# A change to a kernel

A Trainium2 kernel in raw Bass. Each change is traced through the code before it is run; then its result is given, and at the end why.

## The inputs

From the reference program:

~~~python
kernel_name = 'mk_seq_preln_d1_jaxref_r8_c82277'
_drawn_inputs = setup_inputs
def setup_inputs(seed: int=0):
    np.random.seed(seed)
    _w = jnp.asarray
    def _L0_attn_setup():
        import jax, jax.numpy as jnp
        import numpy as np
        D_ATT_IN = 128
        NUM_HEADS = 16
        D_Q = 64
        D_V = 64
        D_MODEL = 128
        def _trunc_normal(key, shape, std):
            return jax.random.truncated_normal(key, -3.0, 3.0, shape, dtype=jnp.float32) * std
        key = jax.random.key(seed)
        k_x, k_q, k_k, k_v, k_o = jax.random.split(key, 5)
        def init_w(k, out_f, in_f):
            s = np.sqrt(2.0 / (in_f + out_f))
            return _trunc_normal(k, (out_f, in_f), s)
        return {'in_features': jax.random.normal(k_x, (4, 256, D_ATT_IN), dtype=jnp.float32), 'w_q': init_w(k_q, NUM_HEADS * D_Q, D_ATT_IN), 'w_k': init_w(k_k, NUM_HEADS * D_Q, D_ATT_IN), 'w_v': init_w(k_v, NUM_HEADS * D_V, D_ATT_IN), 'w_o': init_w(k_o, D_MODEL, NUM_HEADS * D_V)}
    _L0_attn_in = _L0_attn_setup()
    def _L0_ffn_setup():
        import jax, jax.numpy as jnp
        import numpy as np
        E, K, D, H = (8, 2, 128, 256)
        B, S = (1, 128)
        def _grouped_swiglu(x_sorted, counts, w1, w2, w3):
            if hasattr(jax.lax, 'ragged_dot'):
                gs = counts.astype(jnp.int32)
                h = jax.nn.silu(jax.lax.ragged_dot(x_sorted, w1, gs)) * jax.lax.ragged_dot(x_sorted, w3, gs)
                return jax.lax.ragged_dot(h, w2, gs)
            pos = jnp.arange(x_sorted.shape[0])
            eid = jnp.searchsorted(jnp.cumsum(counts), pos, side='right')
            out = jnp.zeros((x_sorted.shape[0], w2.shape[-1]), x_sorted.dtype)
            for e in range(w1.shape[0]):
                xm = jnp.where((eid == e)[:, None], x_sorted, 0.0)
                he = jax.nn.silu(xm @ w1[e]) * (xm @ w3[e])
                out = out + he @ w2[e]
            return out
        key = jax.random.key(seed)
        k0, k1, k2, k3, k4 = jax.random.split(key, 5)
        sD = 1.0 / np.sqrt(D)
        sH = 1.0 / np.sqrt(H)
        return {'hidden_states': jax.random.normal(k0, (B, S, D), jnp.float32), 'gate_w': jax.random.normal(k1, (E, D), jnp.float32) * sD, 'w1': jax.random.normal(k2, (E, D, H), jnp.float32) * sD, 'w2': jax.random.normal(k3, (E, H, D), jnp.float32) * sH, 'w3': jax.random.normal(k4, (E, D, H), jnp.float32) * sD}
    _L0_ffn_in = _L0_ffn_setup()
    _d = {'L0_attn_in_features': _L0_attn_in['in_features'], 'L0_attn_w_q': _L0_attn_in['w_q'], 'L0_attn_w_k': _L0_attn_in['w_k'], 'L0_attn_w_v': _L0_attn_in['w_v'], 'L0_attn_w_o': _L0_attn_in['w_o'], 'L0_ffn_gate_w': _L0_ffn_in['gate_w'], 'L0_ffn_w1': _L0_ffn_in['w1'], 'L0_ffn_w2': _L0_ffn_in['w2'], 'L0_ffn_w3': _L0_ffn_in['w3']}
    _x0 = _d['L0_attn_in_features']
    _d['L0_attn_in_features'] = jax.random.normal(jax.random.fold_in(jax.random.key(seed), 1), (4, 1024, 128), dtype=_x0.dtype)
    del _x0
    return _d
def setup_inputs(seed=0):
    import zlib
    import numpy as np
    out = dict(_drawn_inputs(seed))
    spreads = {}
    factors = {}
    for name, (base, spread) in spreads.items():
        noise = np.random.default_rng([zlib.crc32(name.encode()), seed]).standard_normal(out[name].shape)
        drawn = base * np.exp(spread * noise) if base else spread * noise
        out[name] = jnp.asarray(drawn.astype(out[name].dtype))
    for name, factor in factors.items():
        out[name] = (out[name] * factor).astype(out[name].dtype)
    return out
~~~

## The kernel

This version passes the check below. Parts that the changes do not touch are left out, as marked.

~~~python
from contextlib import ExitStack
import numpy as np
import concourse.bass as bass
from concourse import mybir
P = 128
B, S, D = 4, 1024, 128
E, H, K = 8, 256, 2
F_ATT = 1024
EPS = 1e-5
N_TOK = B * S
QT = S // P
PAIR = 2
NU = PAIR * QT
N_TILES = B * QT
FC = F_ATT // P
GROUPS = [(a, 4) for a in range(0, N_TILES, 4)]
MOST = max(n for _, n in GROUPS)
NG = len(GROUPS)
HEAD, NEXT = 2, 4
ROWS_RING = 16
GROUPS_OF = {a + n: gr for gr, (a, n) in enumerate(GROUPS) for n in range(GROUPS[gr][1])}
ROW = D + 4
VG = D + E
COL_DEST, COL_W = D, D + 1
STRETCH = N_TOK + P
LANES = 8
OUT_LANES = 2 * LANES
MOST_TILES = (K * N_TOK + E * (P - 1)) // P
NT = -(-MOST_TILES // LANES) * LANES
SPARE = NT - K * N_TOK // P
HALF = 4
ROWS_HALF = K * P * sum(n for _, n in GROUPS[:HALF + 1])
# ... lines 33 to 41 stand in the diff
YB_ROWS = K * N_TOK + (E + SPARE) * P
MASK = -3.0e38
IN_RANGE = "counts add up to K * N_TOK, and the expert number of a list entry is clamped to E - 1"
WIDE = H // P * D
SET = 2 * H
LIST0 = 4
RING, AHEAD = 4, 3
# ... lines 49 to 56 stand in the diff
def pieces(c):
    a, apart = CHUNKS[c]
# ... lines 59 to 65 stand in the diff
def build(nc, x, w_q, w_k, w_v, w_o, gate_w, w1, w2, w3, out):
    f32, bf16 = mybir.dt.float32, mybir.dt.bfloat16
    i32, u32 = mybir.dt.int32, mybir.dt.uint32
    ALU, ACT, AX = mybir.AluOpType, mybir.ActivationFunctionType, mybir.AxisListType
    ds = bass.ds
    xs = nc.dram_tensor("expert_rows", (XS_ROWS, ROW), f32, kind="Internal").ap()
    yb = nc.dram_tensor("choice_rows", (YB_ROWS, D), f32, kind="Internal").ap()
    ctx = ExitStack()
    with ctx:
        def sb(name, shape, dt=f32):
            return ctx.enter_context(nc.sbuf_tensor(name, shape, dt))
        def pb(name):
            return ctx.enter_context(nc.psum_tensor(name, [P, 512], f32))
        def sem(name):
            return ctx.enter_context(nc.semaphore(name))
# ... lines 81 to 85 left out
        A_sb, M_sb = sb("A_sb", [P, P]), sb("M_sb", [P, VG + E])
# ... lines 87 to 89 left out
        identf, identb = sb("identf", [P, P]), sb("identb", [P, P], bf16)
        maskb = sb("maskb", [P, P], bf16)
        before = sb("before", [P, P], bf16)
# ... lines 93 to 95 left out
        stretch0 = sb("stretch0", [P, E])
        dests = sb("dests", [P, B // PAIR, PAIR, QT, K])
        xn = sb("xn", [P, 4, D])
        XX = sb("XX", [P, N_TILES, P])
        TL = sb("TL", [P, N_TILES, P + VG])
        first = N_TILES * (P + VG) - 4 * F_ATT
        assert first >= (NU - TV_LEAD) * (P + VG)
        TLf = TL[:, :, :].rearrange("p t c -> p (t c)")
        wq_sb, wk_sb, wo_sb, wv_sb = (TLf[:, first + n * F_ATT:first + (n + 1) * F_ATT] for n in range(4))
# ... lines 105 to 111 stand in the diff
        ve1, ve2 = sb("ve1", [P, N_TILES]), sb("ve2", [P, N_TILES])
        rstd1, rstd2 = sb("rstd1", [P, N_TILES]), sb("rstd2", [P, N_TILES])
        rows = sb("rows", [P, ROWS_RING, K, ROW])
        top, topi = sb("top", [P, N_TILES, 8]), sb("topi", [P, N_TILES, 8], u32)
        dtop, dlog, elog = (sb(n, [P, N_TILES, 8]) for n in ("dtop", "dlog", "elog"))
        esum, einv = sb("esum", [P, N_TILES]), sb("einv", [P, N_TILES])
        hot = sb("hot", [P, N_TILES, K, E], bf16)
        chosen = sb("chosen", [P, N_TILES, E], bf16)
        newc, seen = sb("newc", [P, NG, E], bf16), sb("seen", [P, NG + 1, E], bf16)
# ... lines 121 to 128 stand in the diff
        new, jump, step = (sb(n, [1, SEG]) for n in ("new", "jump", "step"))
        pad0 = sb("pad0", [1, E], i32)
        iotat = sb("iotat", [1, NT])
        past, pasts = sb("past", [1, NT1 * SEG]), sb("pasts", [1, NT1 * SEG])
        e_of, s_of, i_of, r_of = (sb(n, [1, NT]) for n in ("e_of", "s_of", "i_of", "r_of"))
        row0, wcol = sb("row0", [1, NT], i32), sb("wcol", [1, LIST0 + NT], i32)
        padrows = sb("padrows", [P, E + SPARE, ROW])
        xt = sb("xt", [P, LANES, ROW])
        xT = sb("xT", [P, 2, P])
        sil, g = sb("sil", [P, RING, H]), sb("g", [P, RING, H])
        ysb, ydest = sb("ysb", [P, OUT_LANES, D]), sb("ydest", [P, OUT_LANES], u32)
        yf = XX[:, 0:ZF * K * FIN, :].rearrange("p (z k i) d -> p z k i d", z=ZF, k=K)
        pS = [ctx.enter_context(nc.psum_tensor(f"scores{i}", [P, 1024], f32)) for i in range(2)]
        pT, (pM, pO) = [pb("turned0"), pb("turned1")], [pb("mixed"), pb("weighed")]
        bank = [pS[0][:, 0:512], pS[0][:, 512:], pS[1][:, 0:512], pS[1][:, 512:], *pT, pM, pO]
        x_head, x_next, x_mid, x_tail = sem("x_head"), sem("x_next"), sem("x_mid"), sem("x_tail")
        wqk_lo_in, wqk_hi_in, wv_in, wo_in, gw_in, w_in = sem("wqk_lo_in"), sem("wqk_hi_in"), sem("wv_in"), sem("wo_in"), sem("gw_in"), sem("w_in")
# ... lines 146 to 152 stand in the diff
        bn2_rdy, mv2_rdy, ve2_rdy, rstd2_rdy = sem("bn2_rdy"), sem("mv2_rdy"), sem("ve2_rdy"), sem("rstd2_rdy")
        xn_rdy, xx_mm, xx_ev, tl_mm, tl_ev = sem("xn_rdy"), sem("xx_mm"), sem("xx_ev"), sem("tl_mm"), sem("tl_ev")
        s_mm, max_rdy, p_rdy = sem("s_mm"), sem("max_rdy"), sem("p_rdy")
        pt_mm, pt_ev, pv_mm, rinv_rdy, x1_rdy = sem("pt_mm"), sem("pt_ev"), sem("pv_mm"), sem("rinv_rdy"), sem("x1_rdy")
        x2_rdy, top_rdy, topi_rdy = sem("x2_rdy"), sem("top_rdy"), sem("topi_rdy")
        dlog_rdy, elog_rdy, hot_rdy, chosen_rdy = sem("dlog_rdy"), sem("elog_rdy"), sem("hot_rdy"), sem("chosen_rdy")
        newc_rdy, seen_rdy, rank_mm, place_rdy, picked_rdy = sem("newc_rdy"), sem("seen_rdy"), sem("rank_mm"), sem("place_rdy"), sem("picked_rdy")
        esum_rdy, einv_rdy, row_rdy = sem("esum_rdy"), sem("einv_rdy"), sem("row_rdy")
        scattered = [sem(f"scattered{gr}") for gr in range(NG)]
        held = sem("held")
        listing, list_rdy, pad0_rdy, padded = sem("listing"), sem("list_rdy"), sem("pad0_rdy"), sem("padded")
        xt_in = [sem(f"xt_in{j}") for j in range(LANES)]
        y_out = [sem(f"y_out{q}") for q in range(OUT_LANES)]
        xT_mm, xT_rdy, h_mm, sil_rdy, g_rdy = sem("xT_mm"), sem("xT_rdy"), sem("h_mm"), sem("sil_rdy"), sem("g_rdy")
        Wt_rdy, y_mm, y_rdy = sem("Wt_rdy"), sem("y_mm"), sem("y_rdy")
        yf_in = [sem(f"yf_in{j}") for j in range(ZF)]
        sum0, sum1, out_done = sem("sum0"), sem("sum1"), sem("out_done")
        N_DESTS = 1 + sum(len(pieces(c)) for c in range(FIN, NF))
        N_CONST, N_PADS, M_TILES = 6, 10 + K * N_DESTS, NT // LANES
# ... lines 172 to 178 left out
        def chunks(u):
            return sum(-(-blocks(v) // 4) for v in range(u))
        def token_tile(u):
            return u // NU * NU + (u % PAIR) * QT + u % NU // PAIR
        def group_at(s, lag):
            return next((gr for gr, (a, n) in enumerate(GROUPS) if a + n - 1 + lag == s), None)
# ... lines 185 to 191 left out
        def n_xx(s):
            return sum(has_xx(z) for z in range(-XT_LEAD, s + 1))
        def n_tl(s):
            return sum(has_tl(z) for z in range(-TV_LEAD, s + 1))
        def xx_apart(s):
            return s < N_TILES and (s < 0 or blocks(s) * P <= 512)
        def xx_bank(s):
            return pS[s % 2][:, 512:] if xx_apart(s) else pM[:, :]
        LAST_SLOT = N_TILES - 1 + LANES
        assert PLACE_LAG <= LANES
        FIRST_STORE = N_TILES + 3
        def product_bank(m, j):
            return pO if isinstance(m, int) and m == 0 and j < 2 else bank[6 + j % 2]
        block = ctx.enter_context(nc.Block())
        @block.sync
        def _(sp):
            xv = x.rearrange("b (i p) d -> p b i d", p=P)
            Xv = X[:, :, :].rearrange("p (b i) d -> p b i d", b=B)
            sp.dma_start(wo_sb, w_o).then_inc(wo_in, 16)
            for b in range(PAIR):
                sp.dma_start(Xv[:, b, 0:HEAD, :], xv[:, b, 0:HEAD, :]).then_inc(x_head, 16)
            sp.dma_start(wv_sb, w_v.rearrange("(p c) i -> p c i", p=P)).then_inc(wv_in, 16)
            wqv, wkv = (w.rearrange("(p c) i -> p c i", p=P) for w in (w_q, w_k))
            for c, arrived in ((0, wqk_lo_in), (FC // 2, wqk_hi_in)):
                sp.dma_start(wq_sb[:, c:c + FC // 2, :], wqv[:, c:c + FC // 2, :]).then_inc(arrived, 16)
                sp.dma_start(wk_sb[:, c:c + FC // 2, :], wkv[:, c:c + FC // 2, :]).then_inc(arrived, 16)
            for b in range(PAIR):
                sp.dma_start(Xv[:, b, HEAD:NEXT, :], xv[:, b, HEAD:NEXT, :]).then_inc(x_next, 16)
            for b in range(PAIR):
                sp.dma_start(Xv[:, b, NEXT:QT, :], xv[:, b, NEXT:QT, :]).then_inc(x_mid, 16)
            for b in range(PAIR, B):
                sp.dma_start(Xv[:, b, :, :], xv[:, b, :, :]).then_inc(x_tail, 16)
            for half, w in enumerate((w1, w3)):
                sp.dma_start(We[:, :, half * H:(half + 1) * H], w.rearrange("e p h -> p e h")).then_inc(w_in, 16)
            sp.dma_start(w2_sb[:, :].rearrange("p (e d) -> p e d", d=D),
                         w2.rearrange("e (t p) d -> p (e t) d", p=P)).then_inc(w_in, 16)
            sp.wait_ge(pads_rdy, N_PADS)
            sp.dma_start(xs[E * STRETCH:XS_ROWS, :].rearrange("(j p) c -> p j c", p=P),
                         padrows[:, E:, :]).then_inc(padded, 16)
            def load(m, pads=(), between=False):
                _, firsts = nc.values_load_multi_w_load_instructions(
                    row0[0:1, ds(m * LANES, LANES)], engines=[sp.engine], min_val=0, max_val=XS_ROWS - P,
                    skip_runtime_bounds_check_because=IN_RANGE)
                for j, r in enumerate(firsts):
                    if not isinstance(m, int) or m >= 1:
                        sp.wait_ge(y_rdy, m * LANES + j - LANES + 1)
                    sp.dma_start(xt[:, j, :], xs[ds(r, P), :]).then_inc(xt_in[j], 16)
                    for e in range(j, len(pads), LANES):
                        sp.dma_start(xs[ds(pads[e], P), :], padrows[:, e, :]).then_inc(padded, 16)
                    if between:
                        after_load(m * LANES + j)
            def rows_of(groups):
                for gr in groups:
                    sp.wait_ge(scattered[gr], 16 * K * GROUPS[gr][1])
            rows_of(range(HALF + 1))
            sp.wait_ge(list_rdy, 1)
            load(0)
            with sp.Fori(1, M0 - 1) as m:
                load(m)
            sp.wait_ge(pad0_rdy, 1)
            _, starts = nc.values_load_multi_w_load_instructions(
                pad0[0:1, :], engines=[sp.engine], min_val=0, max_val=XS_ROWS - P,
                skip_runtime_bounds_check_because=IN_RANGE)
            load(M0 - 1, starts)
            rows_of(range(HALF + 1, NG))
            sp.wait_ge(padded, 16 * (E + 1))
            sp.wait_ge(list_rdy, 2)
            yv = yb[0:K * N_TOK, :].rearrange("(k c p i) d -> p k c i d", k=K, c=NF, i=FIN)
            def fetch(c):
                wait(sp, sum1, c - ZF + 1)
                for k in range(K):
                    sp.dma_start(yf[:, c % ZF, k, :, :], yv[:, k, c, :, :]).then_inc(yf_in[c % ZF], 16)
            def write(c):
                sp.wait_ge(sum1, c + 1)
                for n, z in pieces(c):
                    sp.dma_start(ov[:, n:n + z, :], X[:, n:n + z, :]).then_inc(out_done, 16)
            def after_load(t):
                if t == FETCH_AT[0]:
                    for q in range(OUT_LANES):
                        sp.wait_ge(y_out[q], 16 * len(range(q, NT0 + NEAR, OUT_LANES)))
                if t in FETCH_AT:
                    fetch(FETCH_AT.index(t))
                if t in WRITE_AT:
                    write(WRITE_AT.index(t))
            with sp.Fori(M0, FETCH_AT[0] // LANES) as m:
# ... lines 277 to 287 stand in the diff
        def _(pool):
            nc.gpsimd.memset(identf[:, :], 0.0).then_inc(const0, 1)
            pool.wait_ge(const0, 1)
            nc.gpsimd.affine_select(out=identf[:, :], in_=identf[:, :], compare_op=ALU.not_equal, fill=1.0,
                                    base=0, pattern=[[-1, P]], channel_multiplier=1).then_inc(ident_rdy, 1)
            nc.gpsimd.memset(halves[:, :], -0.5).then_inc(consts, 1)
            def rstd_1(u0):
                t = slice(u0, u0 + STAT1_GROUP)
                pool.wait_ge(ve1_rdy, u0 // STAT1_GROUP + 1)
# ... lines 297 to 301 left out
            def pad_constants():
                nc.gpsimd.memset(padrows[:, :, :], 0.0).then_inc(const0, 1)
                pool.wait_ge(const0, 2)
                nc.gpsimd.iota(padrows[:, :, COL_DEST].bitcast(u32), [[P, E + SPARE]], base=K * N_TOK,
                               channel_multiplier=1).then_inc(pads_rdy, 1)
            def mask_constants():
# ... lines 308 to 311 left out
                nc.gpsimd.affine_select(out=maskb[:, :], in_=maskb[:, :], compare_op=ALU.is_ge, fill=MASK,
                                        base=0, pattern=[[-1, P]], channel_multiplier=1).then_inc(consts, 1)
                nc.gpsimd.tensor_copy(identb[:, :], identf[:, :]).then_inc(consts, 1)
                nc.gpsimd.affine_select(out=before[:, :], in_=onesb[:, :], compare_op=ALU.is_gt, fill=0.0,
                                        base=0, pattern=[[1, P]], channel_multiplier=-1).then_inc(consts, 1)
                nc.gpsimd.memset(seen[:, 0, :], 0.0).then_inc(consts, 1)
            def routing_constants():
                for k in range(K):
                    D_ = dests[:, :, :, :, k].rearrange("p a h c -> p (a h c)").bitcast(u32)
                    nc.gpsimd.iota(D_[:, 0:FIN * FIN].rearrange("p (c i) -> p c i", i=FIN), [[FIN * P, FIN], [1, FIN]],
                                   base=k * N_TOK, channel_multiplier=FIN).then_inc(pads_rdy, 1)
                    for c in range(FIN, NF):
                        for h, (n, z) in enumerate(pieces(c)):
                            nc.gpsimd.iota(D_[:, n:n + z], [[1, z]], base=k * N_TOK + c * FIN * P + 2 * h,
                                           channel_multiplier=FIN).then_inc(pads_rdy, 1)
                nc.gpsimd.iota(iota8[:, :], [[1, E]], base=0, channel_multiplier=0,
                               allow_small_or_imprecise_dtypes=True).then_inc(pads_rdy, 1)
                nc.gpsimd.iota(stretch0[:, :], [[STRETCH, E]], base=0, channel_multiplier=0,
                               allow_small_or_imprecise_dtypes=True).then_inc(pads_rdy, 1)
                nc.gpsimd.iota(iotat[:, :], [[1, NT]], base=0, channel_multiplier=0,
                               allow_small_or_imprecise_dtypes=True).then_inc(pads_rdy, 1)
                nc.gpsimd.memset(zeros[:, :], 0.0).then_inc(pads_rdy, 1)
                nc.gpsimd.memset(cum[:, :], 0.0).then_inc(pads_rdy, 1)
                nc.gpsimd.memset(taken[:, :], 0.0).then_inc(pads_rdy, 1)
                nc.gpsimd.memset(base[:, :], 0.0).then_inc(pads_rdy, 1)
                nc.gpsimd.memset(wcol[:, 0:LIST0].bitcast(f32), 0.0).then_inc(pads_rdy, 1)
                nc.gpsimd.memset(rows[:, :, :, D:ROW], 0.0).then_inc(pads_rdy, 1)
            def scatter(gr, u, k):
                if (u, k) == (GROUPS[gr][0], 0):
# ... lines 341 to 344 left out
            def store(r, q):
                pool.wait_ge(y_rdy, r * OUT_LANES + q + 1)
                if not isinstance(r, int):
                    pool.sem_inc(held, 1)
                nc.gpsimd.indirect_dma_start(
                    yb, bass.IndirectOffsetOnAxis(ap=ydest[:, q:q + 1], axis=0),
                    ysb[:, q, :], None).then_inc(y_out[q], 16)
# ... lines 352 to 358 left out
            for s in range(LAST_SLOT + 1):
# ... lines 360 to 368 left out
                if gr is not None:
                    a, n = GROUPS[gr]
                    waiting += [(gr, v, k) for v in range(a, a + n) for k in range(K)]
# ... lines 372 to 385 left out
            for t in range(LAST_SLOT + 1 - FIRST_STORE, NT0):
                store(t // OUT_LANES, t % OUT_LANES)
# ... lines 388 to 390 left out
            with pool.Fori(NT0 // OUT_LANES, NT // OUT_LANES) as r:
                for q in range(OUT_LANES):
                    store(r, q)
            for q in range(NT % OUT_LANES):
                store(NT // OUT_LANES, q)
        @block.tensor
        def _(pe):
            mm = nc.tensor.matmul
# ... lines 399 to 406 left out
            def transposes(s):
# ... lines 408 to 414 left out
                nc.tensor.transpose(to[:, 0:P], xn[:, u % 4, :], identf[:, :]).then_inc(xx_mm, 1)
            def scores(u):
                pe.wait_ge(tl_ev, n_tl(u - TV_LEAD))
                k0, w = keys_of(u)[0], blocks(u) * P
                for c in range(0, w, 512):
# ... lines 420 to 422 left out
                    mm(pS[u % 2][:, c:c + n * P], TL[:, u, 0:P], keys, start=True, stop=c + 512 < w)
                mm(pS[u % 2][:, w - P:w], identb[:, :], maskb[:, :], start=False, stop=True).then_inc(s_mm, 1)
            def projections(s):
# ... lines 426 to 433 left out
                mm(pM[:, 0:P], A_sb[:, :], XX[:, u, :], start=True, stop=True)
                mm(pM[:, P:P + VG + E], XX[:, u, :], M_sb[:, :], start=True, stop=True).then_inc(tl_mm, 1)
            def turn(u):
                pe.wait_ge(p_rdy, u + 1)
                for c in range(chunks(u + 1) - chunks(u)):
                    n = chunks(u) + c
                    wait(pe, pt_ev, n - 1)
                    for kt in range(4 * c, min(4 * c + 4, blocks(u))):
                        i = nc.tensor.transpose(pT[n % 2][:, kt % 4 * P:(kt % 4 + 1) * P],
                                                Pr[:, u % 2, kt * P:(kt + 1) * P], identf[:, :])
                    i.then_inc(pt_mm, 1)
            def ranks(gr):
                a, n = GROUPS[gr]
                pe.wait_ge(chosen_rdy, gr + 1)
# ... lines 448 to 454 stand in the diff
                for b in range(n - 1):
                    mm(R_[:, b + 1:, :], onesb[:, :], chosen[:, a + b:a + b + 1, :].to_broadcast([P, n - 1 - b, E]),
                       start=False, stop=False)
                mm(R_, before[:, :], chosen[:, a:a + n, :], start=False, stop=True).then_inc(rank_mm, 1)
            def weigh(u):
                pe.wait_ge(pt_ev, chunks(u + 1))
                wait(pe, logit_rdy, u)
                for kt in range(blocks(u)):
                    i = mm(pO[:, 0:VG], PT[:, u % 2, kt * P:(kt + 1) * P], TL[:, keys_of(u)[0] + PAIR * kt, P:],
                           start=kt == 0, stop=kt == blocks(u) - 1)
                i.then_inc(pv_mm, 1)
            pe.wait_ge(ident_rdy, 1)
            for _ in range(WARM):
                mm(pM[:, 0:P], identf[:, :], identf[:, :], start=True, stop=True)
            pe.wait_ge(gwc_rdy, 1)
            nc.tensor.transpose(pO[:, 0:E], gwc[:, :], identf[0:E, 0:E]).then_inc(gwT_mm, 1)
            pe.wait_ge(wo_in, 16)
            wo_c = wo_sb.rearrange("p (q c) -> p c q", c=FC)
# ... lines 473 to 502 stand in the diff
                nc.tensor.transpose(bank[j % 2][:, 0:P], xt[:, j, 0:D], identf[:, :]).then_inc(xT_mm, 1)
            def up(m, j):
                t = m * LANES + j
                pe.wait_ge(xT_rdy, t + 1)
                pe.wait_ge(Wt_rdy, t + 1)
                for c in range(2 * H // P):
                    i = mm(bank[2 + j % RING][:, c * P:(c + 1) * P], Wt[:, j % RING, c * P:(c + 1) * P],
                           xT[:, j % 2, :], start=True, stop=True)
                i.then_inc(h_mm, 1)
            def down(m, j, w):
# ... lines 513 to 516 left out
                else:
                    wait(pe, y_rdy, min(t, max(1, t - 1)))
                    if t == 2:
                        pe.wait_ge(place_rdy, NG)
                    if t == 0:
                        pe.wait_ge(logit_rdy, N_TILES)
                for c in range(H // P):
                    i = mm(product_bank(m, j)[:, 0:D], g[:, j % RING, c * P:(c + 1) * P],
# ... lines 525 to 527 left out
            def weights_of(m):
                _, w = nc.values_load_multi_w_load_instructions(
# ... lines 530 to 567 left out
            pe.wait_ge(place_rdy, NG)
# ... lines 569 to 586 left out
        def _(act):
            copy = nc.scalar.activation
            act.dma_start(gw_sb[:, :], gate_w).then_inc(gw_in, 16)
            def out_xx(s):
                act.wait_ge(xx_mm, n_xx(s))
                copy(XX[:, s + XT_LEAD, :], xx_bank(s)[:, 0:P], ACT.Copy).then_inc(xx_ev, 1)
            def out_tl(s):
                u = s + TV_LEAD
                act.wait_ge(tl_mm, n_tl(s))
                copy(TL[:, u, :], pM[:, 0:P + VG], ACT.Copy)
                act.wait_ge(sd1_rdy, u // STAT1_GROUP + 1)
                copy(xg[:, u, :], pM[:, P + VG:P + VG + E], ACT.Copy, scale=sd1[:, u:u + 1]).then_inc(tl_ev, 1)
            def out_pt(u):
                for c in range(chunks(u + 1) - chunks(u)):
# ... lines 601 to 603 left out
                    copy(PT[:, u % 2, 4 * c * P:4 * c * P + w], pT[n % 2][:, 0:w], ACT.Copy).then_inc(pt_ev, 1)
            def exps(u):
                w = blocks(u) * P
                act.wait_ge(max_rdy, u + 1)
                copy(Pr[:, u % 2, 0:w], pS[u % 2][:, 0:w], ACT.Exp, bias=negmax[:, u:u + 1], scale=1.0,
                     accum_out=rowsum[:, u:u + 1]).then_inc(p_rdy, 1)
            def weights_of(m, n):
                _, w = nc.values_load_multi_w_load_instructions(
# ... lines 612 to 614 left out
            def stage(m, j, w):
                copy(Wt[:, j % RING, :], W[:, ds(w * (SET // WIDE), SET)], ACT.Copy).then_inc(Wt_rdy, 1)
            def silu(m, j):
                act.wait_ge(h_mm, m * LANES + j + 1)
                copy(sil[:, j % RING, :], bank[2 + j % RING][:, 0:H], ACT.Silu).then_inc(sil_rdy, 1)
            def exp_logits(gr):
                a, n = GROUPS[gr]
                act.wait_ge(dlog_rdy, gr + 1)
                copy(elog[:, a:a + n, :], dlog[:, a:a + n, :], ACT.Exp).then_inc(elog_rdy, 1)
            for s in range(-XT_LEAD, LAST_SLOT + 1):
                if s == N_TILES:
                    act.wait_ge(list_rdy, 1)
                    act.wait_ge(w_in, 48)
                    _, w = nc.values_load_multi_w_load_instructions(
                        wcol[0:1, LIST0:LIST0 + AHEAD + LANES], engines=[act.engine], min_val=0,
                        max_val=(E - 1) * WIDE, skip_runtime_bounds_check_because=IN_RANGE)
                    for j in range(AHEAD):
                        stage(0, j, w[j])
                if s >= N_TILES:
# ... lines 634 to 649 stand in the diff
                    stage(*divmod(s - N_TILES + AHEAD, LANES), w[s - N_TILES + AHEAD])
                if has_tl(s):
                    out_tl(s)
                if is_tile(s):
                    out_pt(s)
                if is_tile(s + S_LEAD):
                    exps(s + S_LEAD)
                if group_at(s, PLACE_LAG) is not None:
                    exp_logits(group_at(s, PLACE_LAG))
# ... lines 659 to 674 left out
            for c in range(N_EARLY, NF):
# ... lines 676 to 679 left out
        def _(dve):
# ... lines 681 to 686 left out
            def variance1(u0):
                t = slice(u0, u0 + STAT1_GROUP)
                dve.wait_ge(mv1_rdy, u0 + STAT1_GROUP)
                v.tensor_scalar(ve1[:, t], mv1[:, t, 1], EPS, None, ALU.add).then_inc(ve1_rdy, 1)
            def norm1(u):
                dve.wait_ge(rstd1_rdy, u // STAT1_GROUP + 1)
                wait(dve, xx_mm, n_xx(u - 4 - XT_LEAD) if u >= 4 else 0)
                v.tensor_scalar(xn[:, u % 4, :], X[:, token_tile(u), :], mv1[:, u, 0:1], rstd1[:, u:u + 1],
                                ALU.subtract, ALU.mult).then_inc(xn_rdy, 1)
            def spread1(u0):
                t = slice(u0, u0 + STAT1_GROUP)
                dve.wait_ge(rstd1_rdy, u0 // STAT1_GROUP + 1)
                v.tensor_tensor(sd1[:, t], ve1[:, t], rstd1[:, t], ALU.mult).then_inc(sd1_rdy, 1)
            def maximum(u):
                dve.wait_ge(s_mm, u + 1)
                v.tensor_reduce(negmax[:, u:u + 1], pS[u % 2][:, 0:blocks(u) * P], AX.X, ALU.max,
# ... lines 703 to 706 left out
            def attend(u):
                dve.wait_ge(rinv_rdy, u + 1)
                dve.wait_ge(pv_mm, u + 1)
                v.scalar_tensor_tensor(out=X[:, token_tile(u), :], in0=pO[:, 0:D], scalar=rinv[:, u:u + 1],
                                       in1=X[:, token_tile(u), :], op0=ALU.mult, op1=ALU.add).then_inc(x1_rdy, 1)
            def gate(u):
                v.scalar_tensor_tensor(out=logit[:, u, :], in0=pO[:, P:VG], scalar=rinv[:, u:u + 1],
                                       in1=xg[:, u, :], op0=ALU.mult, op1=ALU.add).then_inc(logit_rdy, 1)
# ... lines 715 to 720 left out
            def variance2(u):
                dve.wait_ge(mv2_rdy, u + 1)
                v.tensor_scalar(ve2[:, u:u + 1], mv2[:, u, 1:2], EPS, None, ALU.add).then_inc(ve2_rdy, 1)
            def norm2(u):
                dve.wait_ge(rstd2_rdy, u + 1)
                gr = GROUPS_OF.get(u - ROWS_RING)
                if gr is not None and u - ROWS_RING == GROUPS[gr][0]:
                    dve.wait_ge(scattered[gr], 16 * K * GROUPS[gr][1])
                v.tensor_scalar(rows[:, u % ROWS_RING, :, 0:D],
                                X[:, token_tile(u):token_tile(u) + 1, :].to_broadcast([P, K, D]),
                                mv2[:, u, 0:1], rstd2[:, u:u + 1], ALU.subtract, ALU.mult).then_inc(x2_rdy, 1)
# ... lines 732 to 737 left out
            def route(gr):
                a, n = GROUPS[gr]
                t = slice(a, a + n)
                dve.wait_ge(topi_rdy, a + n)
                v.tensor_tensor(hot[:, t, :, :], topi[:, t, 0:K].unsqueeze(3).to_broadcast([P, n, K, E]),
                                iota8[:, :].unsqueeze(1).unsqueeze(1).to_broadcast([P, n, K, E]),
# ... lines 744 to 747 left out
                v.tensor_tensor(chosen[:, t, :], hot[:, t, 0, :], hot[:, t, 1, :], ALU.add).then_inc(chosen_rdy, 1)
                dve.wait_ge(chosen_rdy, gr + 1)
                with nc.allow_low_precision("counts of at most 4"):
                    v.tensor_reduce(newc[:, gr, :], chosen[:, t, :].rearrange("p a e -> p e a"), AX.X,
                                    ALU.add).then_inc(newc_rdy, 1)
                dve.wait_ge(newc_rdy, gr + 1)
                v.tensor_tensor(seen[:, gr + 1, :], seen[:, gr, :], newc[:, gr, :], ALU.add).then_inc(seen_rdy, 1)
            def spread(gr):
                a, n = GROUPS[gr]
                t = slice(a, a + n)
                dve.wait_ge(rstd2_rdy, a + n)
                dve.wait_ge(dtop_rdy, gr + 1)
                v.tensor_tensor(dlog[:, t, :], dtop[:, t, :], rstd2[:, t].unsqueeze(2).to_broadcast([P, n, 8]),
                                ALU.mult).then_inc(dlog_rdy, 1)
# ... lines 762 to 769 stand in the diff
                a, n = GROUPS[gr]
                t = slice(a, a + n)
                r = slice(a % ROWS_RING, a % ROWS_RING + n)
                dve.wait_ge(place_rdy, gr + 1)
                v.tensor_tensor(picked[:, gr % 2, 0:n, :, :], hot[:, t, :, :],
                                place[:, t, :].unsqueeze(2).to_broadcast([P, n, K, E]),
                                ALU.mult).then_inc(picked_rdy, 1)
                dve.wait_ge(elog_rdy, gr + 1)
                v.tensor_reduce(esum[:, t], elog[:, t, :], AX.X, ALU.add).then_inc(esum_rdy, 1)
# ... lines 779 to 785 left out
                with nc.allow_low_precision("row numbers, exact in float32"):
                    v.tensor_reduce(slots[:, t, :], picked[:, gr % 2, 0:n, :, :], AX.X, ALU.add)
                dve.wait_ge(einv_rdy, gr + 1)
                v.tensor_tensor(rows[:, r, :, COL_W], elog[:, t, 0:K], einv[:, t].unsqueeze(2).to_broadcast([P, n, K]),
                                ALU.mult).then_inc(row_rdy, 1)
            n_link = [0]
            def link(i):
                n_link[0] += 1
                i.then_inc(listing, 1)
                dve.wait_ge(listing, n_link[0])
            def whole_tiles(l, above):
                link(v.tensor_scalar(cnti[:, 0:l + 1, :], cnt[:, 0:l + 1, :], float(above), None, ALU.add))
                link(v.tensor_scalar(ntiles[:, 0:l + 1, :], cnti[:, 0:l + 1, :], P.bit_length() - 1, None,
                                     ALU.logical_shift_right))
                link(v.tensor_copy(ntf[:, 0:l + 1, :], ntiles[:, 0:l + 1, :]))
            def passed(n, segments, first):
                m = len(segments)
                past_ = past[:, 0:n * m].rearrange("p (t e) -> p t e", e=m)
# ... lines 804 to 806 left out
                link(v.tensor_tensor(jump[:, 0:m], first[:, 1:m + 1], first[:, 0:m], ALU.subtract))
                link(v.tensor_tensor(step[:, 0:m], jump[:, 0:m], new[:, 0:m], ALU.subtract))
                link(v.tensor_tensor(pasts_, past_, step[:, 0:m].unsqueeze(1).to_broadcast([1, n, m]), ALU.mult))
            def totals(t, segments):
                n, m = t.stop - t.start, len(segments)
                v.tensor_reduce(e_of[:, t], past[:, 0:n * m].rearrange("p (t e) -> p t e", e=m), AX.X, ALU.add)
                link(v.tensor_reduce(s_of[:, t], pasts[:, 0:n * m].rearrange("p (t e) -> p t e", e=m), AX.X, ALU.add))
            def places_of(t, first):
                n = t.stop - t.start
                v.tensor_scalar(wcol[:, LIST0 + t.start:LIST0 + t.stop], e_of[:, t], float(E - 1), float(WIDE),
                                ALU.min, ALU.mult)
                link(v.scalar_tensor_tensor(out=i_of[:, t], in0=s_of[:, t], scalar=first[:, 0:1],
                                            in1=iotat[:, 0:n], op0=ALU.add, op1=ALU.add))
                link(v.tensor_scalar(r_of[:, t], i_of[:, t], float(P), None, ALU.mult))
                v.scalar_tensor_tensor(out=row0[:, t], in0=e_of[:, t], scalar=float(STRETCH), in1=r_of[:, t],
                                       op0=ALU.mult, op1=ALU.add).then_inc(list_rdy, 1)
            def list_full(part):
                t, experts = slice(0, NT0), range(E)
                if part == 0:
                    whole_tiles(0, 0)
                elif part == 1:
                    link(v.tensor_tensor_scan(cum[:, 1:E + 1], ntf[:, 0, :], zeros[:, 0:E], 0.0, ALU.add, ALU.add))
                    link(v.tensor_scalar(cum[:, 1:E + 1], cum[:, 1:E + 1], float(NT0), None, ALU.min))
                    link(v.tensor_tensor(new[:, 0:E], cum[:, 1:E + 1], cum[:, 0:E], ALU.subtract))
                    link(v.tensor_copy(base[:, 0:E], new[:, 0:E]))
                elif part == 2:
                    passed(NT0, experts, taken)
                elif part == 3:
                    totals(t, experts)
                else:
                    places_of(t, taken)
# ... lines 838 to 847 stand in the diff
                elif part == 2:
                    passed(NT1, segments, base)
# ... lines 850 to 858 stand in the diff
                v.tensor_copy(xT[:, j % 2, :], bank[j % 2][:, 0:P]).then_inc(xT_rdy, 1)
            def gated(m, j):
                dve.wait_ge(sil_rdy, m * LANES + j + 1)
                v.tensor_tensor(g[:, j % RING, :], sil[:, j % RING, :], bank[2 + j % RING][:, H:2 * H],
                                ALU.mult).then_inc(g_rdy, 1)
            def weighted(r, q):
                m, j = r * (OUT_LANES // LANES) + q // LANES, q % LANES
                if not isinstance(r, int) or r >= 1:
                    dve.wait_ge(y_out[q], 16 * r)
                v.tensor_copy(ydest[:, q:q + 1], xt[:, j, COL_DEST:COL_DEST + 1].bitcast(u32))
                dve.wait_ge(y_mm, m * LANES + j + 1)
                v.tensor_scalar(ysb[:, q, :], product_bank(m, j)[:, 0:D], xt[:, j, COL_W:COL_W + 1], None,
                                ALU.mult).then_inc(y_rdy, 1)
            def tile_step(r, q):
                def of(q):
                    return r * (OUT_LANES // LANES) + q // LANES, q % LANES
                more = not isinstance(r, int) or r * OUT_LANES + q + 2 < NT
# ... lines 876 to 880 left out
                elif isinstance(r, int) and r >= 1:
                    weighted(r - 1, q + OUT_LANES - 2)
# ... lines 883 to 885 left out
                for u in range(u0, u0 + STAT1_GROUP):
                    aggregate1(u)
                variance1(u0)
            dve.wait_ge(gw_in, 16)
            v.tensor_reduce(gsum[:, :], gw_sb[:, :], AX.X, ALU.add).then_inc(gsum_rdy, 1)
            dve.wait_ge(gsum_rdy, 1)
            v.tensor_scalar(gmean[:, :], gsum[:, :], 1.0 / D, None, ALU.mult).then_inc(gmean_rdy, 1)
            dve.wait_ge(gmean_rdy, 1)
            v.tensor_scalar(gwc[:, :], gw_sb[:, :], gmean[:, 0:1], None, ALU.subtract).then_inc(gwc_rdy, 1)
# ... lines 895 to 906 stand in the diff
            statistics(2 * STAT1_GROUP)
            for s in range(-S_LEAD, LAST_SLOT + 1):
                u1, u2 = s + STAT1_EARLY, s - X1_LAG
                if s == ROUTE_LAG:
                    dve.wait_ge(pads_rdy, N_PADS)
                if s == NU - STAT1_EARLY:
                    dve.wait_ge(x_tail, 32)
                if is_tile(u2):
# ... lines 915 to 954 left out
                part = s - (GROUPS[HALF][0] + GROUPS[HALF][1] - 1 + PLACE_LAG)
# ... lines 956 to 958 left out
            def add_choice(c, k):
                a, apart = CHUNKS[c]
                Xc = pairs[:, a // 2:a // 2 + apart // 2 + 1:apart // 2, :]
                if k == 0:
                    dve.wait_ge(yf_in[c % ZF], 16 * K * (c // ZF + 1))
                else:
                    dve.wait_ge(sum0, c + 1)
                v.tensor_tensor(Xc, Xc, yf[:, c % ZF, k, :, :].rearrange("p (n t) d -> p n (t d)", t=2),
                                ALU.add).then_inc([sum0, sum1][k], 1)
            for t in range(LANES, OUT_LANES + 2):
# ... lines 969 to 971 left out
            with dve.Fori(1, (NT0 + NEAR) // OUT_LANES) as r:
                for q in range(2, OUT_LANES + 2):
                    tile_step(r, q)
            for t in range(NT0 + NEAR + 2, NT):
                tile_step(t // OUT_LANES, t % OUT_LANES)
                for k in range(K):
                    if t - k in ADD_AT:
                        add_choice(ADD_AT.index(t - k), k)
            for t in range(NT - 2, NT):
                weighted(t // OUT_LANES, t % OUT_LANES)
            for c in range(N_EARLY, NF):
                for k in range(K):
# ... lines 984 to 1000 left out
~~~

## The check

Each version is built for the chip and then run in the instruction-level simulator with its race detector on. The run must end, and the outputs must be finite and agree with the reference within bounds. A version can fail by a data race, a semaphore race, a deadlock, NaN or inf, wrong values, a read of memory that it has not written, or a refusal by the build. The simulator fills memory that was never written with NaN and refuses most reads of bytes that still belong to an earlier tile. The race detector takes semaphore waits and drains, with what follows from them, as order. Queue order serves between TensorE's matmuls and transposes, except in the row-tile case below; on another engine it does not order a compute instruction's write after an earlier compute instruction's read, whatever the distance. It also counts as data races, when nothing orders them, two engines on one PSUM bank and 32-partition quadrant, reads included; two matmuls from different row tiles of one tiling mode into one bank and quadrant; and two Pool instructions in which different Q7 cores both read or both write the same 16 partitions, the cores being counted from each operand's start partition. A wait on an engine's compute instruction covers its earlier compute instructions. Most reads of SBUF or PSUM bytes last written under another tensor's name are refused, padding included.

## Change 1, to the kernel above

~~~diff
--- before.py
+++ after.py
@@ -33,9 +33,12 @@
 NT0 = (ROWS_HALF - E * (P - 1)) // P // LANES * LANES
 LISTS = [(0, NT0), (NT0, NT)]
 NEAR = 16
-SEG = 2 * E
+FAR, LATER = 6, 64
+LEVELS = (HALF, FAR, len(GROUPS) - 1)
+SEG = len(LEVELS) * E
 NT1 = NT - NT0
 assert (ROWS_HALF + E * (P - 1)) // P - NT0 <= NEAR
+assert (K * P * sum(n for _, n in GROUPS[:FAR + 1]) + E * (P - 1)) // P <= LATER
 N_PARTS = 5
 M0 = NT0 // LANES
 XS_ROWS = E * STRETCH + SPARE * P
@@ -49,8 +52,8 @@
 FIN = 4
 NF = N_TILES // FIN
 ZF = 4
-CHUNKS = [(0, 2), (4, 2), (8, 2), (12, 2), (16, 8), (18, 2), (22, 4), (28, 2)]
-N_EARLY = 5
+CHUNKS = [(0, 2), (4, 2), (8, 2), (12, 2), (16, 8), (18, 2), (26, 2), (22, 8)]
+N_EARLY, N_LATER = 5, 7
 FETCH_AT = [57, 60, 63, 66, 69]
 ADD_AT = [55, 58, 61, 64, 67]
 WRITE_AT = [67, 70]
@@ -59,7 +62,7 @@
     return [(a, FIN)] if apart == 2 else [(a, 2), (a + apart, 2)]
 XT_LEAD, TV_LEAD, S_LEAD = 3, 2, 1
 STAT1_GROUP, STAT1_EARLY = 4, 12
-WARM, WARM_ON = 5, 3
+WARM, WARM_ON = 5, 8
 NORM1_LEAD = 4
 PV_LAG, X1_LAG, NORM2_LAG = 1, 2, 3
 ROUTE_LAG, RANK_LAG, PLACE_LAG = 2, 3, 3
@@ -105,7 +108,8 @@
         wq_sb, wk_sb, wv_sb = (w.rearrange("p (c d) -> p c d", c=FC) for w in (wq_sb, wk_sb, wv_sb))
         Pr = sb("Pr", [P, 2, S])
         PT = sb("PT", [P, 2, S])
-        woT = PT[:, :, :].rearrange("p z c -> p (z c)")[:, 0:FC * VG].rearrange("p (c q) -> p c q", c=FC)
+        woT = PT[:, 0, 0:FC * P].rearrange("p (c q) -> p c q", c=FC)
+        MT = PT[:, 1, 0:P]
         negmax, rowsum, rinv = (sb(n, [P, N_TILES]) for n in ("negmax", "rowsum", "rinv"))
         bn1, bn2 = sb("bn1", [P, N_TILES, 6]), sb("bn2", [P, N_TILES, 6])
         mv1, mv2 = sb("mv1", [P, N_TILES, 2]), sb("mv2", [P, N_TILES, 2])
@@ -121,8 +125,9 @@
         place = sb("place", [P, N_TILES, E])
         picked = sb("picked", [P, 2, MOST, K, E])
         slots = sb("slots", [P, N_TILES, K], u32)
-        cnt, cnti, ntiles = sb("cnt", [1, 2, E]), sb("cnti", [1, 2, E], i32), sb("ntiles", [1, 2, E], i32)
-        ntf, zeros = sb("ntf", [1, 2, E]), sb("zeros", [1, SEG])
+        NL = len(LEVELS)
+        cnt, cnti, ntiles = sb("cnt", [1, NL, E]), sb("cnti", [1, NL, E], i32), sb("ntiles", [1, NL, E], i32)
+        ntf, zeros = sb("ntf", [1, NL, E]), sb("zeros", [1, SEG])
         cum = sb("cum", [1, SEG + 1])
         taken = sb("taken", [1, E + 1])
         base = sb("base", [1, SEG + 1])
@@ -146,7 +151,8 @@
         const0, ident_rdy, consts, pads_rdy = sem("const0"), sem("ident_rdy"), sem("consts"), sem("pads_rdy")
         A_mm, woT_mm, M_mm, gwT_mm = sem("A_mm"), sem("woT_mm"), sem("M_mm"), sem("gwT_mm")
         A_rdy, M_rdy, gwT_rdy = sem("A_rdy"), sem("M_rdy"), sem("gwT_rdy")
-        gsum_rdy, gmean_rdy, gwc_rdy, wg_mm, wg_rdy = sem("gsum_rdy"), sem("gmean_rdy"), sem("gwc_rdy"), sem("wg_mm"), sem("wg_rdy")
+        gsum_rdy, gmean_rdy, gwc_rdy = sem("gsum_rdy"), sem("gmean_rdy"), sem("gwc_rdy")
+        MT_mm, MT_rdy, MG_mm, MG_rdy = sem("MT_mm"), sem("MT_rdy"), sem("MG_mm"), sem("MG_rdy")
         sd1_rdy, logit_rdy, dtop_rdy = sem("sd1_rdy"), sem("logit_rdy"), sem("dtop_rdy")
         woT_lo_rdy, woT_hi_rdy = sem("woT_lo_rdy"), sem("woT_hi_rdy")
         bn1_rdy, mv1_rdy, ve1_rdy, rstd1_rdy = sem("bn1_rdy"), sem("mv1_rdy"), sem("ve1_rdy"), sem("rstd1_rdy")
@@ -277,11 +283,15 @@
                 load(m)
             for m in range(FETCH_AT[0] // LANES, M_TILES):
                 load(m, between=True)
+            for q in range(OUT_LANES):
+                sp.wait_ge(y_out[q], 16 * len(range(q, LATER, OUT_LANES)))
+            for c in range(N_EARLY, N_LATER):
+                fetch(c)
             for c in range(len(WRITE_AT), N_EARLY):
                 write(c)
             for q in range(OUT_LANES):
                 sp.wait_ge(y_out[q], 16 * len(range(q, NT, OUT_LANES)))
-            for c in range(N_EARLY, NF):
+            for c in range(N_LATER, NF):
                 fetch(c)
             sp.wait_ge(out_done, 16 * sum(len(pieces(c)) for c in range(NF)))
         @block.gpsimd
@@ -448,7 +458,7 @@
                 wait(pe, seen_rdy, gr)
                 pe.wait_ge(tl_ev, n_tl(a + n - 1 + RANK_LAG))
                 R_ = pM[:, 0:n * E].rearrange("p (a e) -> p a e", a=n)
-                if gr in (HALF, NG - 1):
+                if gr in LEVELS:
                     pe.wait_ge(seen_rdy, gr + 1)
                     mm(pM[:, n * E:(n + 1) * E], onesb[:, :], seen[:, gr + 1, :], start=True, stop=True)
                 mm(R_, onesb[:, :], seen[:, gr:gr + 1, :].to_broadcast([P, n, E]), start=True, stop=False)
@@ -473,30 +483,30 @@
             for c in range(FC):
                 nc.tensor.transpose(pT[c // 4][:, c % 4 * P:(c % 4 + 1) * P], wo_c[:, c, :],
                                     identf[:, :]).then_inc(woT_mm, 1)
-            pe.wait_ge(gwT_rdy, 1)
-            for c in range(FC):
-                i = mm(pS[0][:, 512 + c * E:512 + (c + 1) * E], wo_c[:, c, :], M_sb[:, VG:], start=True, stop=True)
-            i.then_inc(wg_mm, 1)
             for _ in range(WARM_ON):
                 mm(pM[:, 0:P], identf[:, :], identf[:, :], start=True, stop=True)
             pe.wait_ge(wv_in, 16)
             pe.wait_ge(woT_lo_rdy, 1)
-            pe.wait_ge(wg_rdy, 1)
             for c in range(FC):
                 if c == FC // 2:
                     pe.wait_ge(woT_hi_rdy, 1)
-                i = mm(pS[1][:, 0:VG], wv_sb[:, c, :], woT[:, c, :], start=c == 0, stop=c == FC - 1)
+                i = mm(pS[1][:, 0:P], wv_sb[:, c, :], woT[:, c, :], start=c == 0, stop=c == FC - 1)
             i.then_inc(M_mm, 1)
             transposes(-XT_LEAD)
             pe.wait_ge(wqk_lo_in, 32)
             for c in range(FC):
                 if c == FC // 2:
+                    pe.wait_ge(M_rdy, 1)
+                    nc.tensor.transpose(pS[1][:, 512:512 + P], M_sb[:, 0:P], identf[:, :]).then_inc(MT_mm, 1)
                     pe.wait_ge(wqk_hi_in, 32)
                 i = mm(pS[0][:, 0:P], wq_sb[:, c, :], wk_sb[:, c, :], start=c == 0, stop=c == FC - 1)
             i.then_inc(A_mm, 1)
+            pe.wait_ge(gwT_rdy, 1)
+            pe.wait_ge(MT_rdy, 1)
+            mm(pO[:, 0:E], MT, M_sb[:, VG:], start=True, stop=True).then_inc(MG_mm, 1)
             transposes(1 - XT_LEAD)
             pe.wait_ge(A_rdy, 1)
-            pe.wait_ge(M_rdy, 1)
+            pe.wait_ge(MG_rdy, 1)
             pe.wait_ge(consts, N_CONST)
             def turn_x(m, j):
                 pe.wait_ge(xt_in[j], 16 * (m + 1))
@@ -634,16 +644,15 @@
                     silu(0, s - N_TILES)
                 if s == -XT_LEAD:
                     act.wait_ge(woT_mm, FC)
-                    copy(woT[:, FC // 2:, 0:P], pT[1][:, :].rearrange("p (c q) -> p c q", q=P),
+                    copy(woT[:, FC // 2:, :].rearrange("p c q -> p (c q)"), pT[1][:, :],
                          ACT.Copy).then_inc(woT_hi_rdy, 1)
-                    act.wait_ge(wg_mm, 1)
-                    copy(woT[:, :, P:], pS[0][:, 512:512 + FC * E].rearrange("p (c e) -> p c e", e=E),
-                         ACT.Copy).then_inc(wg_rdy, 1)
                     act.wait_ge(M_mm, 1)
-                    copy(M_sb[:, 0:VG], pS[1][:, 0:VG], ACT.Copy).then_inc(M_rdy, 1)
+                    copy(M_sb[:, 0:P], pS[1][:, 0:P], ACT.Copy).then_inc(M_rdy, 1)
                 if has_xx(s):
                     out_xx(s)
                 if s == -XT_LEAD:
+                    act.wait_ge(MT_mm, 1)
+                    copy(MT, pS[1][:, 512:512 + P], ACT.Copy).then_inc(MT_rdy, 1)
                     act.wait_ge(A_mm, 1)
                     copy(A_sb[:, :], pS[0][:, 0:P], ACT.Copy, scale=float(F_ATT) ** -0.5).then_inc(A_rdy, 1)
                 if s >= N_TILES:
@@ -762,8 +771,8 @@
             def places(gr):
                 a, n = GROUPS[gr]
                 dve.wait_ge(rank_mm, gr + 1)
-                if gr in (HALF, NG - 1):
-                    link(v.tensor_copy(cnt[:, gr // (NG - 1), :], pM[0:1, n * E:(n + 1) * E]))
+                if gr in LEVELS:
+                    link(v.tensor_copy(cnt[:, LEVELS.index(gr), :], pM[0:1, n * E:(n + 1) * E]))
                 v.tensor_tensor(place[:, a:a + n, :], pM[:, 0:n * E].rearrange("p (a e) -> p a e", a=n),
                                 stretch0[:, :].unsqueeze(1).to_broadcast([P, n, E]), ALU.add).then_inc(place_rdy, 1)
             def place_rows(gr):
@@ -838,10 +847,10 @@
             def list_rest(part):
                 t, segments = slice(NT0, NT), range(SEG)
                 if part == 0:
-                    v.tensor_tensor(pad0[:, :], cnt[:, 1, :], stretch0[0:1, :], ALU.add).then_inc(pad0_rdy, 1)
-                    whole_tiles(1, P - 1)
+                    v.tensor_tensor(pad0[:, :], cnt[:, NL - 1, :], stretch0[0:1, :], ALU.add).then_inc(pad0_rdy, 1)
+                    whole_tiles(NL - 1, P - 1)
                 elif part == 1:
-                    link(v.tensor_copy(base[:, E:SEG], ntf[:, 0, :]))
+                    link(v.tensor_copy(base[:, E:SEG], ntf[:, 0:NL - 1, :].rearrange("p a e -> p (a e)")))
                     link(v.tensor_tensor(new[:, :], ntf[:, :, :].rearrange("p a e -> p (a e)"), base[:, 0:SEG],
                                          ALU.subtract))
                     link(v.tensor_tensor_scan(cum[:, 1:], new[:, :], zeros[:, :], 0.0, ALU.add, ALU.add))
@@ -850,9 +859,10 @@
                 elif part == 3:
                     totals(t, segments)
                 else:
-                    link(v.scalar_tensor_tensor(
-                        out=e_of[:, t], in0=past[:, :].rearrange("p (t e) -> p t e", e=SEG)[:, :, E - 1],
-                        scalar=float(-E), in1=e_of[:, t], op0=ALU.mult, op1=ALU.add))
+                    for n in range(1, NL):
+                        link(v.scalar_tensor_tensor(
+                            out=e_of[:, t], in0=past[:, :].rearrange("p (t e) -> p t e", e=SEG)[:, :, n * E - 1],
+                            scalar=float(-E), in1=e_of[:, t], op0=ALU.mult, op1=ALU.add))
                     places_of(t, base)
             def out_x(m, j):
                 dve.wait_ge(xT_mm, m * LANES + j + 1)
@@ -895,12 +905,14 @@
             dve.wait_ge(gwT_mm, 1)
             v.tensor_copy(M_sb[:, VG:], pO[:, 0:E]).then_inc(gwT_rdy, 1)
             dve.wait_ge(woT_mm, FC // 2)
-            v.tensor_copy(woT[:, 0:FC // 2, 0:P], pT[0][:, :].rearrange("p (c q) -> p c q", q=P)).then_inc(woT_lo_rdy, 1)
+            v.tensor_copy(woT[:, 0:FC // 2, :].rearrange("p c q -> p (c q)"), pT[0][:, :]).then_inc(woT_lo_rdy, 1)
             dve.wait_ge(x_head, 32)
             statistics(0)
             for u in range(NORM1_LEAD):
                 norm1(u)
             spread1(0)
+            dve.wait_ge(MG_mm, 1)
+            v.tensor_copy(M_sb[:, P:VG], pO[:, 0:E]).then_inc(MG_rdy, 1)
             dve.wait_ge(x_next, 32)
             statistics(STAT1_GROUP)
             dve.wait_ge(x_mid, 32)
~~~

### Trace

1. Hunks in order.
   - Constants: `FAR, LATER = 6, 64`, `LEVELS = (4, 6, 7)`, `SEG` goes from 16 to 24, and one assert is added.
   - `CHUNKS` entries 6 and 7 become (26,2) and (22,8); `N_LATER = 7`. `WARM_ON` goes from 3 to 8.
   - `woT` becomes `PT[:, 0, 0:1024]`; `MT = PT[:, 1, 0:P]`.
   - `cnt`, `cnti`, `ntiles`, `ntf` get NL = 3 rows.
   - Semaphores: `wg_mm`, `wg_rdy` go; `MT_mm`, `MT_rdy`, `MG_mm`, `MG_rdy` come.
   - SP: an earlier fetch of chunks 5 and 6 behind `y_out`.
   - PE ranks: a count for groups 4, 6, 7 in pM.
   - PE setup: the wg matmuls go (pS[0] upper bank); M is 128 wide in pS[1] lower bank; a transpose of M goes into `pS[1][:, 512:640]`; the MG matmul goes into pO.
   - ACT: narrower `M_sb` copy, a `MT` copy after `out_xx(-3)`.
   - DVE: counts by level, `pad0` from the last row, list parts over three levels, `woT` low half, a copy of pO to `M_sb[:, P:VG]`.

2. Constants. K*N_TOK = 8192, MOST_TILES = 9208//128 = 71, NT = 72. ROWS_HALF = 256*20 = 5120, NT0 = 4104//128 = 32, NT1 = 40. New assert: groups 0..6 hold 28 tiles, 7168 + 1016 = 8184, //128 = 63 <= 64. It holds. `past` and `pasts` grow by 40*8*4 = 1280 bytes each, plus a few hundred bytes elsewhere. The SBUF total cannot be formed from the printed lines.

3. CHUNKS. Entry 4 covers 16,17,24,25; entry 5 covers 18..21; entry 6 covers 26..29; entry 7 covers 22,23,30,31. With 0..15 every slot is covered once. Pieces for 4..7 are 2+1+1+2 = 6, against 2+1+2+1 = 6 before, so `N_PADS` stays right. `add_choice` for (22,8) slices 11:16:4, giving pairs 11 and 15, that is slots 22,23,30,31.

4. Is the early fetch of 5 and 6 too early? Slots 18..21 and 26..29 are positions 2..5 of batches 2 and 3. The last unit is 16 + 2*5 + 1 = 27, in group 27//4 = 6 = FAR. All rows of groups 0..6 belong in the first 64 list entries if the list is by level. SP waits `16 * len(range(q, 64, 16))` = 64 on each `y_out[q]`, which is four stores each. `fetch(5)` waits sum1 >= 2 and `fetch(6)` waits sum1 >= 3, both before the slot reuse of c - 4. `fetch(7)` uses slot 3 and waits sum1 >= 4. Nothing in this order needs the later `write(c)`.

5. List by levels. `base[:, 8:24]` takes `ntf[:, 0:2, :]` flattened, 16 values into 16. `new` is 24 values minus `base[0:24]`. The loop over n = 1, 2 reads the `past` columns 7 and 15 and subtracts 8 for each, which brings e_of of a later level back into 0..7. Each is linked, so DVE's own read after write is ordered. `cnt` row 2 is group 7, used for `pad0`. `places(6)` adds a linked copy into row 1, read first by `whole_tiles(2, 127)`. Its source pM[0:1, 32:40] is written by the added ranks matmul, before the group's `rank_mm` increment. These hold.

6. `woT` and `MT`. `woT` has 8*128 = 1024 columns in PT row 0, `MT` sits in row 1, so they are disjoint. PE reads `MT` after `pe.wait_ge(MT_rdy, 1)`. PT row 1 is next written by `out_pt(1)`, behind `pt_mm`, which comes from later PE transposes and so covers the MG matmul. Algebra: `mm(pO[:, 0:E], MT, M_sb[:, VG:])` gives MT.T @ gwT = M @ gwT, the same product as the removed path.

7. pO. The gwT transpose writes it, DVE reads it and raises `gwT_rdy`, and PE waits for that before the MG matmul. DVE reads again after `MG_mm`, and PE waits `MG_rdy` before the main sequence. The bank is ordered.

8. Does the setup order deadlock? PE: M_mm, transpose of unit 0, four A matmuls, wait M_rdy, MT transpose, four A matmuls, wait MT_rdy. ACT: wait M_mm, raise M_rdy, `out_xx(-3)`, wait MT_mm, raise MT_rdy, wait A_mm. DVE runs `norm1(0..3)` before it waits `MG_mm`. No cycle appears in the printed lines.

9. Which bank does the MT transpose share? `transposes(-XT_LEAD)` is s = -3. `xx_apart(-3)` is true because s < 0. `xx_bank(-3)` is `pS[-3 % 2][:, 512:]`, and -3 % 2 is 1 in Python, hence `pS[1][:, 512:]`. The hidden lines that set `to` are not printed, but the consumer is: `copy(XX[:, s + XT_LEAD, :], xx_bank(s)[:, 0:P], ACT.Copy)`, which for s = -3 reads `pS[1][:, 512:640]`. The new transpose writes exactly `pS[1][:, 512:512 + P]`. `has_xx(-3)` is unprinted too; it has to be true for XX[:, 0] to exist, as `n_xx` sums from -XT_LEAD.

10. Is ACT's read finished before PE's new write? PE between the two transposes waits on `wqk_lo_in`, a DMA semaphore of SP, and `M_rdy >= 1`. ACT raises `M_rdy` with the `M_sb[:, 0:P]` copy, which stands before `out_xx(-3)` in its queue. So `M_rdy` covers nothing of the XX copy. That copy raises `xx_ev`, and no printed line between the two PE writes waits on it. In the other direction, `MT_mm` is waited on after `out_xx(-3)`, so it does not order that read either.

11. Could another chain close it? `MT_rdy` comes from ACT after `out_xx(-3)`, but PE waits for it only after the MT transpose. `xn_rdy` comes from DVE; for u < 4 `norm1` waits `xx_mm` at 0 only, never an ACT read. Nothing ties the read to the write. The Trainium skill's PSUM page says that a TensorE write and a ScalarE read of one bank and quadrant must be kept apart by semaphore. Here even the bytes are the same: a late copy would put transposed M into XX[:, 0].

12. Remaining places. `transposes(-2)` uses `pS[0][:, 512:]`, no longer touched by wg, so dropping `wg_rdy` leaves no hole there. The M copy reads the lower bank of pS[1], apart from the MT transpose's upper bank. `WARM_ON` = 8 only adds matmuls into pM before its first use.

13. Weighing: the list, the chunks, the MG path and the pO ordering hold. The MT transpose into `pS[1][:, 512:640]` is unordered with ACT's `out_xx(-3)` read of the same bytes, on every schedule. The forecast is that the detector reports a data race early in setup; wrong values would be only a possible consequence.

Verdict before the run: it fails with a data race (chance of passing: 5 in 100).

### Result

The version failed with a data race.

~~~text
PsumBankConflict: PSUM bank conflict (core 0): PE WRITE(scores1) and the earlier Activation READ(scores1) both use PSUM bank 3, partitions 0-31, and nothing orders them: the earlier instruction is Activation instruction #4 and engine PE is only synchronized with Activation instructions through #3.
Prior Instruction I-3326 : ACT Activation wait:S[xx_mm]>=1 out=[dt.float32@XX_set:[[4096, 128], [1, 128]]] in=[dt.float32@scores1_set+512:[[1024, 128], [1, 128]], 0, 1, 0] func=ActivationFunctionType.Copy  update:S[xx_ev]++1
Current Instruction I-1371 :  PE Matmult wait:S[M_rdy]>=1 out=[dt.float32@scores1_set+512:[[1024, 128], [1, 128]]] in=[dt.float32@identf_set:[[128, 128], [1, 128]], dt.float32@M_sb_set:[[144, 128], [1, 128]]] start_tensor_calc=True stop_tensor_calc=True is_transpose=True tile_size=(128, 128) tile_position=(0, 0)  update:S[MT_mm]++1
~~~

## Trying a fix

Steps 9 and 10 found this. The message's Activation READ of `scores1` is `out_xx(-3)`, instruction #4; PE, held only by `M_rdy`, is synchronized through #3. The MT transpose needs a wait on `xx_ev`, which that read raises. Waiting there keeps the transpose and its bank.

~~~diff
--- before.py
+++ after.py
@@ -498,4 +498,5 @@
                 if c == FC // 2:
                     pe.wait_ge(M_rdy, 1)
+                    pe.wait_ge(xx_ev, n_xx(-XT_LEAD))
                     nc.tensor.transpose(pS[1][:, 512:512 + P], M_sb[:, 0:P], identf[:, :]).then_inc(MT_mm, 1)
                     pe.wait_ge(wqk_hi_in, 32)
~~~

`n_xx(-XT_LEAD)` is 1, and ACT raises `xx_ev` to 1 only after its copy out of `pS[1][:, 512:640]`. That copy needs `xx_mm >= 1`, which PE has already issued, and it precedes ACT's wait on `MT_mm`, so no cycle forms. The next use of the bank comes after PE's wait on `MT_rdy`. No count or space changes. What remains is a second fault hidden behind the first, in left-out lines or in the three-level list; that risk is moderate. Chance of passing: 85 in 100.

The patched version passed the check.

The pass confirms that the added wait closes the reported pair and that nothing else stops this version in the simulator; the patched version was not run on a chip. It cures the fault: the transpose keeps its bank and follows ACT's read. PE gives up issuing it, and the A matmuls after it, ahead of that read. Another place, untested, is ACT's queue, with `out_xx(-3)` put before the `M_sb` copy that raises `M_rdy`.

## Why change 1 failed

By the check's rule a wait on an engine's compute instruction covers that instruction and the engine's earlier compute instructions, never a later one. Before the change, no printed setup instruction after `transposes(-XT_LEAD)` wrote that half of `pS[1]`: the A matmuls and `transposes(1 - XT_LEAD)` write to `pS[0]`. The next PE write there, called from left-out lines, comes after the printed `pe.wait_ge(A_rdy, 1)`, and ACT raises `A_rdy` after `out_xx(-3)`.

A chip is exposed too (not run). The PSUM page says a TensorE write meeting a ScalarE read in one bank and quadrant raises `PSUM_COLLISION` and returns wrong data; a late ACT copy would also put turned M into `XX[:, 0]`.

The trace in hindsight. Steps 9 to 11 decided it, and they hold. Recounted: 9208 // 128 = 71, NT = 72, NT0 = 32, NT1 = 40, 1280 bytes of growth for each of `past` and `pasts`, 63 <= 64, six pieces, unit 27 in group 6. Step 9 rested on the left-out `to` and `has_xx(-3)`; the message confirms the read, its bank and its columns. Its `wait:S[xx_mm]>=1` also bears out that `n_xx(-XT_LEAD)` is 1, which the try took from the left-out `has_xx`. The patched version keeps the list, the early fetches and the chunks unchanged, so the findings of steps 3 to 5 stand in the simulator, as does the absence of a setup deadlock in step 8.

To carry over. When a change puts a new PE write into a PSUM bank already in use, find the last access there by each other engine in the same quadrants. Check that PE's waits cover each of them, directly or through a chain of waits: a semaphore raised by that access or by a later compute instruction of its engine does so, one raised by an earlier instruction does not.
